# A change to a kernel

A Trainium2 kernel in raw Bass. Each change is traced through the code before it is run; then its result is given, and at the end why.

## The inputs

From the reference program:

~~~python
kernel_name = 'mk_gnn_preln_d1_gnn_r8_b86b4c'
_drawn_inputs = setup_inputs
def setup_inputs(seed: int=0):
    np.random.seed(seed)
    _w = jnp.asarray
    def _rec_inputs():
        import jax
        import jax.numpy as jnp
        _gk = jax.random.key(seed)
        x = -0.000202 + 1 * jax.random.normal(jax.random.fold_in(_gk, 1), (12500, 64), jnp.float32)
        src = jax.random.randint(jax.random.fold_in(_gk, 2), (400000,), 0, 12500, jnp.int32)
        dst = jax.random.randint(jax.random.fold_in(_gk, 3), (400000,), 0, 12500, jnp.int32)
        _o = jnp.argsort(dst, stable=True)
        src = src[_o]
        dst = dst[_o]
        return (x, src, dst)
    x, src, dst = _rec_inputs()
    def _L0_gnn_setup():
        import jax, jax.numpy as jnp
        import numpy as np
        N = 12500
        E = 150000
        D = 64
        L = 3
        key = jax.random.key(seed)
        ks = jax.random.split(key, 8)
        s = 1.0 / np.float32(np.sqrt(D))
        x = jax.random.normal(ks[0], (N, D), jnp.float32)
        edge_index = jax.random.randint(ks[1], (2, E), 0, N, dtype=jnp.int32)
        W1 = jax.random.normal(ks[2], (L, D, D), jnp.float32) * s
        b1 = jnp.zeros((L, D), jnp.float32)
        W2 = jax.random.normal(ks[3], (L, D, D), jnp.float32) * s
        b2 = jnp.zeros((L, D), jnp.float32)
        Wf = jax.random.normal(ks[4], (D, D), jnp.float32) * s
        bf = jnp.zeros((D,), jnp.float32)
        return {'x': x, 'edge_index': edge_index, 'W1': W1, 'b1': b1, 'W2': W2, 'b2': b2, 'Wf': Wf, 'bf': bf}
    _L0_gnn_all = _L0_gnn_setup()
    _L0_gnn_in = {k: v for k, v in _L0_gnn_all.items() if k in ('W1', 'b1', 'W2', 'b2', 'Wf', 'bf')}
    del _L0_gnn_all
    return {'x': x, 'src': src, 'dst': dst, 'L0_gnn_W1': _L0_gnn_in['W1'], 'L0_gnn_b1': _L0_gnn_in['b1'], 'L0_gnn_W2': _L0_gnn_in['W2'], 'L0_gnn_b2': _L0_gnn_in['b2'], 'L0_gnn_Wf': _L0_gnn_in['Wf'], 'L0_gnn_bf': _L0_gnn_in['bf']}
def setup_inputs(seed=0):
    import zlib
    import numpy as np
    out = dict(_drawn_inputs(seed))
    spreads = {'L0_gnn_b1': (0.0, 0.1), 'L0_gnn_b2': (0.0, 0.1), 'L0_gnn_bf': (0.0, 2.0)}
    factors = {'x': 119.276}
    for name, (base, spread) in spreads.items():
        noise = np.random.default_rng([zlib.crc32(name.encode()), seed]).standard_normal(out[name].shape)
        drawn = base * np.exp(spread * noise) if base else spread * noise
        out[name] = jnp.asarray(drawn.astype(out[name].dtype))
    for name, factor in factors.items():
        out[name] = (out[name] * factor).astype(out[name].dtype)
    return out
~~~

## The kernel

This version passes the check below. Parts that the changes do not touch are left out, as marked.

~~~python
from contextlib import ExitStack
import numpy as np
import concourse.bass as bass
from concourse import mybir
from concourse.alu_op_type import AluOpType as ALU
F32, F16, F8 = mybir.dt.float32, mybir.dt.float16, mybir.dt.float8e4
I32, U16, U8 = mybir.dt.int32, mybir.dt.uint16, mybir.dt.uint8
ACT = mybir.ActivationFunctionType
AX = mybir.AxisListType
ds = bass.ds
P = 128
N, D, L, E = 12500, 64, 3, 400000
KT = -(-N // P)
NP = KT * P
TAIL = N - (KT - 1) * P
HALF = NP // 2
HALF_T = KT // 2
REST = (N - (HALF_T - 1) * 2 * P) // 2
HROWS = 2
HI = 32
# ... lines 21 to 29 stand in the diff
FAN = EC // GRAN
LAST_START = (E - WIN) // GRAN
KG = 7
GROUPS = WT // KG
KINDS = 3
RK_UNIT = 16.0
COUNT_UNIT = 2.0 ** -9
WEIGHT_UNIT = 2.0 ** -6
# ... lines 38 to 43 left out
QW = P // QN
# ... lines 45 to 47 left out
COLS = 2 * WORDS + 1
PSLOTS = 2
LAG = 2
WR = 6
NB = 448
SBB = 4
SBC = NB * SBB
SBH = SBC // 2
SBT = SBC // P
SB = NP // SBC
CK = 7
CH = KT // CK
RING = 4
ROUND = 2
# ... lines 62 to 66 left out
MB = 4
BLOCKS = -(-HALF_T // MB)
# ... lines 69 to 73 left out
SCALED = 2.0 ** 10
# ... lines 75 to 81 stand in the diff
        def sb(name, shape, dt):
            return ctx.enter_context(nc.sbuf_tensor(name, shape, dt))
# ... lines 84 to 88 left out
        edges_dram = scratch("edges_dram", (E * 2,), I32)
        h0_dram = scratch("h0_dram", (NP, D), F32)
# ... lines 91 to 94 left out
        hT = sb("hT", [P, HALF], F32)
        msg = sb("msg", [P, KT, D], F32)
# ... lines 97 to 100 left out
        W1b = sb("W1b", [P, L, P], F32)
        W2b = sb("W2b", [P, L, P], F32)
        Wfb = sb("Wfb", [P, P], F32)
        b1s = sb("b1s", [P, L], F32)
# ... lines 105 to 107 left out
        ident = sb("ident", [P, P], F32)
        ident16 = sb("ident16", [P, P], F16)
        ones = sb("ones", [P, P], F32)
        row_iota = sb("row_iota", [P, P], F16)
        word_iota = sb("word_iota", [P, WORDS], F16)
        node_less = sb("node_less", [P, WT], F32)
        row_base = sb("row_base", [P, WT], F32)
# ... lines 115 to 121 left out
        good = sb("good", [P, 4], F32)
        fits = sb("fits", [P, L, 2], F32)
# ... lines 124 to 129 stand in the diff
        arena = sb("arena", [P, ARENA], U8)
        def view(at, shape, dt, rows=P):
            size = {F32: 4, I32: 4, F16: 2, U16: 2, U8: 1}[dt]
            n = size * int(np.prod(shape))
            assert at % 4 == 0 and at + n <= ARENA
            v = arena[0:rows, at:at + n].bitcast(dt)
            if len(shape) == 2:
                v = v.rearrange("p (a b) -> p a b", a=shape[0])
            if len(shape) == 3:
                v = v.rearrange("p (a b c) -> p a b c", a=shape[0], b=shape[1])
# ... lines 140 to 158 stand in the diff
        hot_c, at = view(at, [SLOTS, HW, CPITCH], F16)
        stage, at = view(at, [2, HBYTES // 2], U16)
        ctile, build_end = view(at, [2, HBYTES], U8)
        acc_high, at = view(build_end, [SB, 2, NB], F32)
        ring0, at = view(at, [RING0, CK * SBH], U8)
# ... lines 164 to 171 stand in the diff
        U, at = view(at, [SBH], F32)
        hN, at = view(at, [SBH], F32)
        V, at = view(at, [SBH], F32)
        x_t, at = view(at, [SBT, D], F32)
        out_t, at = view(at, [SBT, D], F32)
        ring_last, at = view(at, [CK * SBH], U8)
# ... lines 178 to 183 left out
        tile_h, at = view(0, [D], F32)
        tile_agg, at = view(at, [D], F32)
        tile_x, at = view(at, [D], F32)
        tile_z, at = view(at, [D], F32)
        tile_hn, at = view(at, [D], F32)
        tile_m, at = view(at, [D], F32)
        zT_g, at = view(at, [P], F32, D)
        uT_g, at = view(at, [P], F32, D)
        hT_g, at = view(at, [P], F32, D)
        vT_g, at = view(at, [P], F32, D)
        e_dst, at = view(at, [1], I32)
        e_src, at = view(at, [1], I32)
        e_to, at = view(at, [1], I32)
        e_srcf, at = view(at, [1], F32)
        e_seen, at = view(at, [1], F32)
        e_msg, at = view(at, [D], F32)
        e_agg, at = view(at, [D], F32)
        e_diag, at = view(at, [P], F32)
        e_same, at = view(at, [P], F32)
        e_before, at = view(at, [P], F32)
# ... lines 204 to 212 stand in the diff
                        "counts_stored_0", "counts_stored_1",
            "hidden0_done", "hidden0_kept", "message0_done", "message_kept",
# ... lines 215 to 222 left out
            "dst_loaded", "src_loaded", "messages", "sums", "vector", "tensor", "added")} for l in range(L)]
# ... lines 224 to 228 left out
        def link(ins, eng):
            chain[0] += 1
            ins.then_inc(s["vector_chain"], 1)
            eng.wait_ge(s["vector_chain"], chain[0])
        passed = {e: sem(f"waits_passed_{e}") for e in ("sync", "scalar", "tensor", "gpsimd")}
        def wait_alone(eng, semaphore, value):
            eng.wait_ge(semaphore, value)
            if not isinstance(value, int):
                eng.sem_inc(passed[{"SP": "sync", "Activation": "scalar", "PE": "tensor", "Pool": "gpsimd"}[eng.engine.name]], 1)
        TILE_SIGNALS = {"tensor": [3] + [6] * (L - 1) + [4], "scalar": [2] + [4] * (L - 1) + [3],
# ... lines 239 to 245 stand in the diff
            return t * each[l + 1] + KT * sum(each[:l + 1])
# ... lines 247 to 258 left out
        stacked_h0 = parts[:].rearrange("p k c -> p (k c)").bitcast(F32).rearrange("p (k w d) -> p k w d", w=2, d=D)
        key_bank = ps[:, 3, :].bitcast(F16)[:, 0:KINDS * P].rearrange("p (j c) -> p j c", j=KINDS)
# ... lines 261 to 266 stand in the diff
            return UNITS * ROUND + g * CH
        TAIL_UNITS = UNITS - FUSED
# ... lines 269 to 275 stand in the diff
        def _(sp):
            def edge_rows(a):
# ... lines 278 to 288 stand in the diff
            for r in (slice(0, D), slice(D, P)):
# ... lines 290 to 292 left out
            sp.wait_ge(s["blocks_cleared"], 3)
            for to, frm in weights:
                if to.ndim == 3 and to.shape[0] == P and frm.ndim == 2:
# ... lines 296 to 308 stand in the diff
                for d in range(2):
# ... lines 310 to 338 left out
            def load_stretch(sbase, l):
                g = sbase + (l - 1) * SB
                for c in range(CH):
                    if c >= RING:
                        wait_alone(sp, s["counts_unpacked"], chunks_before(g) + c - RING + 1)
                    elif not isinstance(g, int):
                        before = max(k for k in range(CH) if k % RING == c % RING)
                        wait_alone(sp, s["counts_unpacked"], chunks_before(g) + before + 1 - CH)
                    elif g:
                        before = max(k for k in range(CH) if k % RING == c % RING)
                        sp.wait_ge(s["counts_unpacked"], chunks_before(g) + before + 1 - CH)
                    elif c < RING0:
                        before = max(n for n in range(ROUND * UNITS) if n % RING0 == c)
# ... lines 352 to 385 stand in the diff
                sp.dma_start(tile_h, (h0_dram if l <= 0 else h_dram)[rows, :]).then_inc(gs["loaded"], 16)
                if l >= 0:
                    sp.dma_start(tile_agg, agg_dram[rows, :]).then_inc(gs["loaded"], 16)
                if l == L - 1:
                    sp.dma_start(tile_x[0:n], x[ds(i * P, n), :]).then_inc(gs["loaded"], 16)
# ... lines 391 to 400 left out
            def edges(l):
# ... lines 402 to 405 left out
                with sp.Fori(0, EDGE_CHUNKS) as c:
                    sp.dma_start(e_dst, dst[ds(c * P, P)].unsqueeze(1)).then_inc(es[l]["dst_loaded"], 16)
                    sp.dma_start(e_src, src[ds(c * P, P)].unsqueeze(1)).then_inc(es[l]["src_loaded"], 16)
                    wait_alone(sp, es[l]["added"], c * 16 + 16)
            general(sp, tile, edges)
        @block.gpsimd
# ... lines 412 to 430 stand in the diff
            nc.gpsimd.tensor_scalar(row_iota[:], row_iota[:], 1.0 / RK_UNIT, 0.0, ALU.mult, ALU.add).then_inc(
# ... lines 432 to 449 stand in the diff
                if t % KG == 0 or t < WR:
                    pool.wait_ge(s["starts_found"], t // KG + 1)
                if t >= WR:
                    pool.wait_ge(s["keys_turned"], t - WR + 1)
# ... lines 454 to 481 left out
            def edges(l):
# ... lines 483 to 485 left out
                with pool.Fori(0, EDGE_CHUNKS) as c:
# ... lines 487 to 493 left out
                    pool.indirect_dma_start(agg_dram, bass.IndirectOffsetOnAxis(ap=e_to, axis=0), e_agg, None,
                                            bounds_check=NP - 1, oob_is_err=False).then_inc(es[l]["added"], 16)
            general(pool, None, edges)
        @block.vector
# ... lines 498 to 545 stand in the diff
            link(v.tensor_tensor(tmp, tmp, var, ALU.mult), dve)
# ... lines 547 to 555 stand in the diff
                return v.tensor_tensor(out, numbers.rearrange("p (m two) -> p m two", two=2).unsqueeze(1).to_broadcast(shape),
# ... lines 557 to 616 left out
            def lower_parts(l, n):
                t = slice(n * CK, (n + 1) * CK)
                dve.wait_ge(s["scale_made"], l + 1)
                dve.wait_ge(s["upper_made"], l * CH + n + 1)
                v.scalar_tensor_tensor(parts[:, t, D:P], msg[:, t, :], scal[:, l, 5:6], parts[:, t, 0:D], ALU.mult,
                                       ALU.subtract).then_inc(s["parts_made"], 1)
# ... lines 623 to 663 left out
            def finish(l, i, w):
# ... lines 665 to 668 left out
                if l < L - 1:
                    to = halves[:, ds(i * 7 + first, n), :, :]
                    v.tensor_tensor(to, bank, b2row[:, l + 1:l + 2, :].unsqueeze(1).to_broadcast([P, n, 2, D]),
                                    ALU.add).then_inc(s["m_kept"], 1)
                    dve.wait_ge(s["m_kept"], g * 2 + w + 1)
                    v.tensor_reduce(peak[:, ds(i * 2 + w, 1)], to, AX.XYZ, ALU.max,
                                    apply_absolute_value=True).then_inc(s["peak_found"], 1)
# ... lines 676 to 686 stand in the diff
                first = before[0] < l
# ... lines 688 to 714 left out
            for k in range(BUILD * HG):
# ... lines 716 to 724 left out
                if h == 2 and u >= 0:
# ... lines 726 to 739 stand in the diff
            unpack_tail(ROUND * FUSED + 1)
# ... lines 741 to 776 left out
                dve.wait_ge(gs["loaded"], tiles_before("loaded", l, i) + TILE_SIGNALS["loaded"][l + 1])
# ... lines 778 to 792 left out
            def edges(l):
                with dve.Fori(0, EDGE_CHUNKS) as c:
# ... lines 795 to 810 left out
                    v.tensor_tensor(e_agg, e_agg, ps[:, 7, 0:D], ALU.add).then_inc(es[l]["vector"], 1)
            general(dve, tile, edges)
# ... lines 813 to 824 stand in the diff
                    act.wait_ge(s["fans_counted"], n - 1)
                for k in range(KG):
                    a.activation(sign_out[:, n % 2, k, :], fan(n)[:, k, 0:FAN], ACT.Sign, scale=-1.0,
# ... lines 828 to 835 stand in the diff
            a.activation(stat[:, 2, :], stat[:, 1, :], ACT.Sqrt).then_inc(s["root_made"], 1)
            def relate_rows(t):
# ... lines 838 to 844 stand in the diff
# ... lines 845 to 848 left out
# ... lines 849 to 858 stand in the diff
# ... lines 859 to 861 left out
                to = stage[:, h % 2, :].rearrange("p (m g two) -> p g m two", g=HI, two=2)[:, q % 2 * QW:(q % 2 + 1) * QW, :, :]
# ... lines 863 to 870 left out
            def upper_parts(l, n):
                t = slice(n * CK, (n + 1) * CK)
                if l == 1:
                    if n < CH - ROUND:
                        act.wait_ge(s["sums_done"], SBB * (FUSED + 1))
                    else:
                        act.wait_ge(s["sums_done"], SBB * UNITS)
                    act.wait_ge(s["m_kept"], 2 * (n // ROUND + 1))
                if l == 2:
                    last = SB - 1
                    if n < CH - 1:
                        act.wait_ge(s["counts_used"], used_before(last) + n + 1)
                    else:
                        act.wait_ge(s["sums_done"], (UNITS + SB) * SBB)
                    if n >= EARLY[l]:
                        act.wait_ge(s["m_kept"], 2 * l * SB)
                a.activation(parts[:, t, 0:D], msg[:, t, :], ACT.Copy, scale=scal[:, l, 5:6]).then_inc(s["upper_made"], 1)
            for k in range(BUILD * HG):
# ... lines 889 to 894 left out
# ... lines 895 to 914 stand in the diff
# ... lines 915 to 953 left out
            def tile(l, i):
# ... lines 955 to 963 left out
                if l < L - 1:
                    act.wait_ge(gs["tensor"], pe_before + (2 if l == -1 else 5))
                    a.activation(vT_g, ps[0:D, 4, 0:P], relu, bias=b1s[0:D, l + 1:l + 2]).then_inc(gs["scalar"], 1)
            general(act, tile, None)
# ... lines 968 to 973 stand in the diff
                if n >= 2:
                    pe.wait_ge(s["fans_counted"], n - 1)
# ... lines 976 to 981 left out
            def turn_keys(n):
                pe.wait_ge(windows_gathered[n % WR], 16 * (n // WR + 1))
                pe.wait_ge(s["rows_relative"], n + 1)
# ... lines 985 to 1005 stand in the diff
                for q in (2 * k, 2 * k + 1):
                    if q >= PSLOTS:
                        pe.wait_ge(s["batch_kept"], q - PSLOTS + 1)
                    for c in range(QW):
                        w = q % 2 * QW + c
                        last = t.matmul(product(q)[:, c, 0:COLS], hot_r[:, slot, w, :], hot_c8[:, slot, w, 0:COLS], start=True,
                                        stop=True)
# ... lines 1013 to 1019 stand in the diff
                if m:
                    pe.wait_ge(s["message_kept"], m)
                for c in range(min(MB, HALF_T - m * MB)):
                    last = t.matmul(ps[:, 2, c * P:(c + 1) * P], uS[:, c * P:(c + 1) * P], W2b[:, 0, :], start=True, stop=True)
                last.then_inc(s["message0_done"], 1)
# ... lines 1025 to 1033 left out
            def add_bank(u, b):
# ... lines 1035 to 1042 left out
                for c in range(ROUND):
                    pe.wait_ge(s["low_unpacked" if b < 2 else "counts_unpacked"], ROUND * u + c + 1)
                    last = multiply_chunk(u, c, b, b % 2, c == ROUND - 1)
                last.then_inc(s["sums_done"], 1)
            for k in range(BUILD * HG):
# ... lines 1048 to 1056 stand in the diff
                    add_bank(unit_of(j), h)
# ... lines 1058 to 1188 left out
~~~

## The check

Each version is built for the chip and then run in the instruction-level simulator with its race detector on. The run must end, and the outputs must be finite and agree with the reference within bounds. A version can fail by a data race, a semaphore race, a deadlock, NaN or inf, wrong values, a read of memory that it has not written, or a refusal by the build. The simulator fills memory that was never written with NaN and refuses most reads of bytes that still belong to an earlier tile.

## Change 1, to the kernel above

~~~diff
--- before.py
+++ after.py
@@ -21,9 +21,11 @@
 LP = 25
 HBYTES = LP * HI * 4
 ROWB = HROWS * HBYTES
-HSRC = 2 * HBYTES
 WIN = 128
 WT = NP // 2 // P
+EVENS = -(-WT // 2)
+def pair_at(place):
+    return 2 * place if place < EVENS else 2 * (place - EVENS) + 1
 GRAN = 16
 EP = 125
 EC = E // EP
@@ -75,7 +77,8 @@
 SCALED_LIMIT = 2.0 ** 15
 EPS = 1e-5
 LN_SUM_TO_MEAN = 1.0 / D
-CONSTANTS = 11
+CONSTANTS = 13
+X_PIECES = [(0, 3), (3, 4), (4, 7)]
 def gnn_kernel(nc, x, src, dst, W1, b1, W2, b2, Wf, bf, out):
     ctx = ExitStack()
     with ctx:
@@ -124,6 +127,7 @@
         good_i = sb("good_i", [1, 1], I32)
         row_edges = sb("row_edges", [P, BUILD * QN, QW], F16)
         key_now = sb("key_now", [P, 2, KINDS, P // 2, 2], F16)
+        keys_row = sb("keys_row", [P, 2, WIN], F16)
         rk_now = sb("rk_now", [P, WIN], F16)
         uS = sb("uS", [P, MB * P], F32)
         ARENA = 108032
@@ -140,19 +144,23 @@
             return v, at + n
         dst_t, at = view(0, [EC], I32, EP)
         src_t, at = view(at, [EC], I32, EP)
-        pk, at = view(at, [EC, 2], I32, EP)
+        pk, at = view(at, [FAN, 2 * GRAN], I32, EP)
         e1, at = view(at, [EC], I32, EP)
         e2, at = view(at, [EC], I32, EP)
-        e3, at = view(at, [EC], F32, EP)
+        shift, at = view(at, [EP], F32, EP)
+        firsts, at = view(at, [FAN], F32, EP)
         e4, at = view(at, [EC], I32, EP)
-        e5 = hT[0:EP, 0:EC]
-        pk_row = pk.bitcast(F32).rearrange("p (c f) -> p c f", f=2) if len(pk.shape) == 2 else pk.bitcast(F32)
-        pk_half = pk.rearrange("p c f -> p (c f)").bitcast(F16).rearrange("p (c f) -> p c f", f=4)
-        dst_before = msg[:].rearrange("p k d -> p (k d)").bitcast(I32)[0:EP, 0:EC]
+        e5 = hT[0:EP, 0:EC].bitcast(I32)
+        def by_units(a):
+            return a.rearrange("p (c g) -> p c g", g=GRAN)
+        pk_words = pk.rearrange("p c f -> p (c f)")
+        pk_row = pk_words.bitcast(F32).rearrange("p (c f) -> p c f", f=2 * GRAN)[:, :, 0:GRAN]
+        pk_half = pk_words.bitcast(F16).rearrange("p (c f) -> p c f", f=4 * GRAN)
+        pk_column, pk_weight = pk_half[:, :, 2 * GRAN:3 * GRAN], pk_half[:, :, 3 * GRAN:4 * GRAN]
         step = parts[:].rearrange("p k c -> p (k c)").bitcast(F32)
         scrap = row_edges[:].rearrange("p a b -> p (a b)")
         nodes = scrap.bitcast(F32)[0:EP, 0:KG * P]
-        tops = scrap.bitcast(F32)[0:EP, KG * P:KG * P + 1]
+        tops = firsts[:, 0:1]
         rises = scrap.bitcast(F32)[0:EP, KG * P + 2:KG * P + 2 + FAN + 1]
         sign_out = scrap[:, 2 * (KG * P + 4 + FAN + 1):][:, 0:2 * KG * FAN].rearrange("p (a k f) -> p a k f", a=2, k=KG)
         hot_r, at = view(0, [SLOTS, HW, P], F16)
@@ -164,8 +172,10 @@
         spread, at = view(at, [WIDE, 2, CK * SBH], U8)
         win, at = view(at, [WR, 2 * WIN], I32)
         assert at <= ARENA
-        win_row = win.rearrange("p t c -> p (t c)").bitcast(F32).rearrange("p (t c f) -> p t c f", c=WIN, f=2)
-        win_half = win.rearrange("p t c -> p (t c)").bitcast(F16).rearrange("p (t c f) -> p t c f", c=WIN, f=4)
+        win_words = win.rearrange("p t c -> p (t c)")
+        win_row = win_words.bitcast(F32).rearrange("p (t c f) -> p t c f", t=WR, f=2 * GRAN)[:, :, :, 0:GRAN]
+        win_half = win_words.bitcast(F16).rearrange("p (t c f) -> p t c f", t=WR, f=4 * GRAN)
+        win_keys = win_half[:, :, :, 2 * GRAN:4 * GRAN].rearrange("p t c (j g) -> p t j c g", j=2)
         hot_c8 = hot_c.rearrange("p h c w -> p (h c w)").bitcast(F8).rearrange(
             "p (h c b) -> p h c b", h=SLOTS, c=HW)
         zP, at = view(0, [SBC], F32)
@@ -204,9 +214,9 @@
         below, at = view(at, [P], F32)
         ps = ctx.enter_context(nc.psum_tensor("ps", [P, 8, 512], F32))
         s = {n: sem(n) for n in (
-            "dst_loaded", "src_loaded", "before_cleared", "before_loaded", "x_loaded", "weights_loaded", "blocks_cleared",
-            "constants_made", "x_padded", "tops_made", "rises_made", "steps_made", "fans_made", "fans_counted", "starts_found",
-            "low_bits_cut", "bits_scaled", "edges_packed", "edges_stored",
+            "dst_loaded", "src_loaded", "x_even_loaded", "x_odd_loaded", "weights_loaded", "blocks_cleared",
+            "constants_made", "x_padded", "shift_made", "firsts_made", "firsts_shifted", "rises_made", "steps_made", "fans_made", "fans_counted", "starts_found",
+            "columns_cut", "edges_packed", "edges_stored",
             "vector_chain", "variance_made", "root_made", "h0_made", "h0_stored", "h0_turned", "h0_kept",
             "x_centred", "squares_made", "rows_relative", "keys_turned", "keys_kept", "cols_made", "hots_made",
             "batch_multiplied", "batch_kept", "counts_turned",
@@ -239,7 +249,7 @@
                         "vector": [2] + [3] * (L - 1) + [3], "loaded": [16] + [32] * (L - 1) + [48],
                         "stored": [16] + [32] * (L - 1) + [16]}
         EDGE_CHUNKS = E // P
-        TURNS = -(-HALF_T // 4)
+        BOTH = (slice(0, 2 * EVENS), slice(2 * EVENS, KT))
         WEIGHT_LOADS = 16
         def tiles_before(kind, l, t):
             each = TILE_SIGNALS[kind]
@@ -261,6 +271,12 @@
         def product(quarter):
             bank = 4 + 2 * (quarter % PSLOTS)
             return ps[:, bank:bank + 2, :].rearrange("p two n -> p (two n)").rearrange("p (c n) -> p c n", n=PITCH)
+        SCALE_AT = 2 * BLOCKS + 2
+        def parts_at(k):
+            n = k - SCALE_AT
+            if n > 2:
+                n = n // 2 + 1 if n % 2 == 0 else 0
+            return n - 1 if 1 <= n <= CH else None
         def unit_of(j):
             return j - AHEAD if j >= AHEAD else -1
         def chunks_before(g):
@@ -269,7 +285,7 @@
         def used_before(g):
             return TAIL_UNITS + g * (CH - 1)
         def fan(n):
-            return ps[:, n % 2 * 4:n % 2 * 4 + 4, :].rearrange("p b n -> p (b n)").rearrange(
+            return ps[:, (n + 1) % 2 * 4:(n + 1) % 2 * 4 + 4, :].rearrange("p b n -> p (b n)").rearrange(
                 "p (c n) -> p c n", n=256)[:, 0:KG, :]
         block = ctx.enter_context(nc.Block())
         @block.sync
@@ -278,11 +294,18 @@
                 return a.rearrange("(p c) -> p c", p=EP)
             for r in (slice(0, 112), slice(112, EP)):
                 sp.dma_start(dst_t[r], edge_rows(dst)[r]).then_inc(s["dst_loaded"], 16)
-            sp.wait_ge(s["before_cleared"], 1)
-            for a, b in ((0, 112), (112, EP - 1)):
-                sp.dma_start(dst_before[a + 1:b + 1], edge_rows(dst)[a:b]).then_inc(s["before_loaded"], 16)
             for r in (slice(0, 112), slice(112, EP)):
                 sp.dma_start(src_t[r], edge_rows(src)[r]).then_inc(s["src_loaded"], 16)
+            whole = (WT - 1) * 2 * P
+            def pairs(a, odd):
+                return a[0:whole, :].rearrange("(k two p w) d -> two p k (w d)", two=2, p=P, w=2)[odd]
+            def last_pair(a):
+                return a[whole:N, :].rearrange("(p w) d -> p (w d)", w=2)
+            msg_rows = msg[:].rearrange("p (k w) d -> p k (w d)", w=2)
+            sp.wait_ge(s["x_padded"], 1)
+            sp.dma_start(msg_rows[:, 0:EVENS - 1, :], pairs(x, 0)).then_inc(s["x_even_loaded"], 16)
+            sp.dma_start(msg_rows[0:REST, EVENS - 1, :], last_pair(x)).then_inc(s["x_even_loaded"], 16)
+            sp.dma_start(msg_rows[:, EVENS:WT, :], pairs(x, 1)).then_inc(s["x_odd_loaded"], 16)
             weights = [(W1s[0:D], W1.rearrange("l k m -> k l m")), (W1s[D:P], W1.rearrange("l k m -> k l m")),
                        (W2s[:], W2.rearrange("l k m -> k l m")), (Wfs[:], Wf),
                        (b2row[:], b2.rearrange("l d -> (l d)").partition_broadcast(P)), (bfrow[:], bf.partition_broadcast(P))]
@@ -296,13 +319,15 @@
                     to = to.rearrange("p l d -> p (l d)")
                 with nc.allow_non_contiguous_dma(reason="192 biases"):
                     sp.dma_start(to, frm).then_inc(s["weights_loaded"], 16)
-            sp.wait_ge(s["edges_packed"], 1)
+            sp.wait_ge(s["edges_packed"], 2)
             for r in (slice(0, 112), slice(112, EP)):
-                sp.dma_start(edges_dram.rearrange("(p c) -> p c", p=EP)[r], pk.rearrange("p c f -> p (c f)")[r]).then_inc(
-                    s["edges_stored"], 16)
+                sp.dma_start(edges_dram.rearrange("(p c) -> p c", p=EP)[r], pk_words[r]).then_inc(s["edges_stored"], 16)
             sp.wait_ge(s["h0_made"], 2)
-            sp.dma_start(h0_dram.rearrange("(k p w) d -> p k (w d)", p=P, w=2),
-                         stacked_h0.rearrange("p k w d -> p k (w d)")).then_inc(s["h0_stored"], 16)
+            h0_rows = stacked_h0.rearrange("p k w d -> p k (w d)")
+            sp.dma_start(pairs(h0_dram, 0), h0_rows[:, 0:EVENS - 1, :]).then_inc(s["h0_stored"], 16)
+            sp.dma_start(h0_dram[whole:NP, :].rearrange("(p w) d -> p (w d)", w=2), h0_rows[:, EVENS - 1, :]).then_inc(
+                s["h0_stored"], 16)
+            sp.dma_start(pairs(h0_dram, 1), h0_rows[:, EVENS:WT, :]).then_inc(s["h0_stored"], 16)
             def store_counts(k):
                 sp.wait_ge(s["counts_turned"], k + 1)
                 j, h = k // HG, k % HG
@@ -352,34 +377,37 @@
                         sp.wait_ge(s["counts_unpacked"], before + 1)
                     sp.dma_start(ring(c % RING).rearrange("p (k n) -> p k n", k=CK),
                                  counts_rows[c][:, :, ds(sbase * SBH, SBH)]).then_inc(counts_loaded[c % RING], 16)
-            def load_x(sbase):
-                sp.dma_start(x_t.rearrange("p (k w) d -> p k (w d)", w=2),
-                             x[ds((sbase - 1) * SBC, SBC), :].rearrange("(k p w) d -> p k (w d)", p=P, w=2)).then_inc(
-                    s["x_again"], 16)
-            for l in range(1, L):
-                load_stretch(0, l)
-                with sp.Fori(1, SB) as i:
-                    if l == L - 1:
-                        load_x(i)
-                    load_stretch(i, l)
-                    if l == L - 1:
-                        wait_alone(sp, s["out_made"], 2 * i)
-                        sp.dma_start(out[ds((i - 1) * SBC, SBC), :].rearrange("(k p w) d -> p k (w d)", p=P, w=2),
-                                     out_t.rearrange("p (k w) d -> p k (w d)", w=2)).then_inc(s["out_stored"], 16)
-            sp.wait_ge(s["out_made"], 2 * (SB - 1))
-            last = (SB - 1) * SBC
-            pieces = [(slice(0, 6), last, P), (slice(6, 7), (WT - 1) * 2 * P, REST)]
-            for k, at, n in pieces:
-                rows = (k.stop - k.start) * 2 * n
-                sp.dma_start(x_t.rearrange("p (k w) d -> p k (w d)", w=2)[0:n, k, :],
-                             x[at:at + rows, :].rearrange("(k p w) d -> p k (w d)", p=n, w=2)).then_inc(s["x_again"], 16)
-            sp.wait_ge(s["out_made"], 2 * SB)
-            for k, at, n in pieces:
-                rows = (k.stop - k.start) * 2 * n
-                sp.dma_start(out[at:at + rows, :].rearrange("(k p w) d -> p k (w d)", p=n, w=2),
-                             out_t.rearrange("p (k w) d -> p k (w d)", w=2)[0:n, k, :]).then_inc(s["out_stored"], 16)
-            sp.wait_ge(s["out_stored"], 16 * (SB - 1 + 2))
-            sp.wait_ge(s["h0_stored"], 16)
+            def stretch_rows(a, st, piece, mine):
+                lo, hi = X_PIECES[piece]
+                place = st * KG + lo
+                mine = mine.rearrange("p (k w) d -> p k (w d)", w=2)
+                if place <= EVENS - 1 < place + hi - lo:
+                    assert hi - lo == 1
+                    return last_pair(a), mine[0:REST, lo, :]
+                odd = int(place >= EVENS)
+                k = place - odd * EVENS
+                return pairs(a, odd)[:, k:k + hi - lo, :], mine[:, lo:hi, :]
+            def load_x(st):
+                for piece in range(len(X_PIECES)):
+                    frm, to = stretch_rows(x, st, piece, x_t)
+                    sp.dma_start(to, frm).then_inc(s["x_again"], 16)
+            def store_out(st):
+                sp.wait_ge(s["out_made"], 2 * (st + 1))
+                for piece in range(len(X_PIECES)):
+                    to, frm = stretch_rows(out, st, piece, out_t)
+                    sp.dma_start(to, frm).then_inc(s["out_stored"], 16)
+            load_stretch(0, 1)
+            with sp.Fori(1, SB) as i:
+                load_stretch(i, 1)
+            load_stretch(0, 2)
+            load_x(0)
+            for st in range(1, SB):
+                load_stretch(st, 2)
+                store_out(st - 1)
+                load_x(st)
+            store_out(SB - 1)
+            sp.wait_ge(s["out_stored"], 48 * SB)
+            sp.wait_ge(s["h0_stored"], 48)
             def tile(l, i):
                 rows = ds(i * P, P)
                 n = TAIL if isinstance(i, int) else P
@@ -412,19 +440,22 @@
         def _(pool):
             for blocks in (W1b, W2b, Wfb):
                 nc.gpsimd.memset(blocks[:], 0.0).then_inc(s["blocks_cleared"], 1)
-            nc.gpsimd.memset(dst_before[0:1], 0).then_inc(s["before_cleared"], 1)
+            nc.gpsimd.memset(msg[:, 2 * EVENS - 2:2 * EVENS, :], 0.0).then_inc(s["x_padded"], 1)
             nc.gpsimd.memset(ones[:], 1.0).then_inc(s["constants_made"], 1)
-            nc.gpsimd.iota(nodes, pattern=[[2 * P, KG], [2, P]], base=0, channel_multiplier=0,
+            pool.wait_ge(s["constants_made"], 1)
+            nc.gpsimd.affine_select(out=shift, in_=ones[0:EP, 0:EP], compare_op=ALU.is_equal, fill=0.0, base=1,
+                                    pattern=[[-1, EP]], channel_multiplier=1).then_inc(s["shift_made"], 1)
+            nc.gpsimd.iota(nodes, pattern=[[4 * P, KG], [2, P]], base=0, channel_multiplier=0,
                            allow_small_or_imprecise_dtypes=True).then_inc(s["constants_made"], 1)
-            nc.gpsimd.iota(node_less[:], pattern=[[2 * P, WT]], base=0, channel_multiplier=2,
-                           allow_small_or_imprecise_dtypes=True).then_inc(s["constants_made"], 1)
-            nc.gpsimd.iota(row_base[:], pattern=[[2 * P, WT]], base=0, channel_multiplier=2,
-                           allow_small_or_imprecise_dtypes=True).then_inc(s["constants_made"], 1)
+            for a in (node_less, row_base):
+                for to, count, base in ((a[:, 0:EVENS], EVENS, 0), (a[:, EVENS:WT], WT - EVENS, 2 * P)):
+                    nc.gpsimd.iota(to, pattern=[[4 * P, count]], base=base, channel_multiplier=2,
+                                   allow_small_or_imprecise_dtypes=True).then_inc(s["constants_made"], 1)
             nc.gpsimd.iota(row_iota[:], pattern=[[1, P]], base=0, channel_multiplier=0,
                            allow_small_or_imprecise_dtypes=True).then_inc(s["constants_made"], 1)
             nc.gpsimd.iota(word_iota[:], pattern=[[1, WORDS]], base=0, channel_multiplier=0,
                            allow_small_or_imprecise_dtypes=True).then_inc(s["constants_made"], 1)
-            pool.wait_ge(s["constants_made"], 6)
+            pool.wait_ge(s["constants_made"], 8)
             nc.gpsimd.tensor_scalar(node_less[:], node_less[:], 1.0, -0.5, ALU.mult, ALU.add).then_inc(s["constants_made"], 1)
             nc.gpsimd.tensor_scalar(row_base[:], row_base[:], -HI * HROWS / RK_UNIT, 0.0, ALU.mult, ALU.add).then_inc(
                 s["constants_made"], 1)
@@ -432,18 +463,10 @@
                 s["constants_made"], 1)
             nc.gpsimd.affine_select(out=ident[:], in_=ones[:], compare_op=ALU.is_equal, fill=0.0, base=0,
                                     pattern=[[-1, P]], channel_multiplier=1).then_inc(s["constants_made"], 1)
-            pool.wait_ge(s["constants_made"], 10)
+            pool.wait_ge(s["constants_made"], 12)
             nc.gpsimd.tensor_copy(ident16[:], ident[:]).then_inc(s["constants_made"], 1)
-            pool.wait_ge(s["constants_made"], CONSTANTS)
-            pool.wait_ge(s["rises_made"], 1)
-            nc.gpsimd.memset(msg[:, KT - 2:KT, :], 0.0).then_inc(s["x_padded"], 1)
-            pool.wait_ge(s["x_padded"], 1)
-            msg_rows = msg[:].rearrange("p (k w) d -> p k (w d)", w=2)
-            whole = (HALF_T - 1) * 2 * P
-            pool.dma_start(msg_rows[:, 0:HALF_T - 1, :], x[0:whole, :].rearrange("(k p w) d -> p k (w d)", p=P, w=2)).then_inc(
-                s["x_loaded"], 16)
-            pool.dma_start(msg_rows[0:REST, HALF_T - 1, :], x[whole:N, :].rearrange("(p w) d -> p (w d)", w=2)).then_inc(
-                s["x_loaded"], 16)
+            pool.wait_ge(s["columns_cut"], 1)
+            nc.gpsimd.tensor_copy(pk_column, by_units(e5)).then_inc(s["edges_packed"], 1)
             pool.wait_ge(s["edges_stored"], 32)
             nc.gpsimd.memset(hot_c[:, :, :, WORDS:WORDS + 1].bitcast(U16), 0x38).then_inc(s["constants_made"], 1)
             def gather(t):
@@ -498,48 +521,58 @@
         def _(dve):
             v = nc.vector
             dve.wait_ge(s["dst_loaded"], 32)
-            v.tensor_copy(tops, dst_t[:, 0:1]).then_inc(s["tops_made"], 1)
-            dve.wait_ge(s["before_loaded"], 32)
+            v.tensor_copy(firsts, by_units(dst_t)[:, :, 0]).then_inc(s["firsts_made"], 1)
             dve.wait_ge(s["constants_made"], CONSTANTS)
             link(v.memset(rises[:, FAN:FAN + 1], float(FAN)), dve)
-            v.tensor_tensor(rises[:, 0:FAN], dst_t.rearrange("p (c g) -> p c g", g=GRAN)[:, :, 0],
-                            dst_before.rearrange("p (c g) -> p c g", g=GRAN)[:, :, 0], ALU.subtract).then_inc(
-                s["rises_made"], 1)
-            dve.wait_ge(s["tops_made"], 1)
-            for n in range(GROUPS):
-                v.tensor_scalar(step[0:EP, n * KG * P:(n + 1) * KG * P], nodes, float(2 * P * KG * n), tops, ALU.add,
-                                ALU.is_gt).then_inc(s["steps_made"], 1)
+            dve.wait_ge(s["firsts_made"], 1)
+            def node_steps(n):
+                places = range(n * KG, (n + 1) * KG)
+                for run in ([p for p in places if p < EVENS], [p for p in places if p >= EVENS]):
+                    if run:
+                        a, b = run[0], run[-1] + 1
+                        last = v.tensor_scalar(step[0:EP, a * P:b * P], nodes[:, 0:(b - a) * P], float(2 * P * pair_at(a)), tops,
+                                               ALU.add, ALU.is_gt)
+                last.then_inc(s["steps_made"], 1)
+            node_steps(0)
+            dve.wait_ge(s["firsts_shifted"], 1)
+            v.tensor_tensor(rises[:, 0:FAN], firsts, ps[0:EP, 0, 0:FAN], ALU.subtract).then_inc(s["rises_made"], 1)
+            for n in range(1, GROUPS):
+                node_steps(n)
             dve.wait_ge(s["src_loaded"], 32)
-            v.tensor_scalar(e1, src_t, 3, None, ALU.bitwise_and).then_inc(s["low_bits_cut"], 1)
-            v.tensor_scalar(e2, src_t, 4, None, ALU.bitwise_and).then_inc(s["low_bits_cut"], 1)
-            v.tensor_scalar(e3, src_t, float(HSRC), None, ALU.is_ge)
-            link(v.tensor_scalar(e4, src_t, 8, None, ALU.logical_shift_right), dve)
-            link(v.scalar_tensor_tensor(pk_half[:, :, 2], e3, -float(LP), e4, ALU.mult, ALU.add), dve)
-            link(v.tensor_scalar(e4, src_t, 3, HI - 1, ALU.logical_shift_right, ALU.bitwise_and), dve)
-            link(v.scalar_tensor_tensor(e5, e3, float(HI), e4, ALU.mult, ALU.add), dve)
-            link(v.scalar_tensor_tensor(pk_row[:, :, 0], dst_t, float(HI * HROWS), e5, ALU.mult, ALU.add), dve)
-            dve.wait_ge(s["bits_scaled"], 2)
-            v.tensor_tensor(pk_half[:, :, 3], e1.bitcast(F32), e2.bitcast(F32), ALU.mult).then_inc(s["edges_packed"], 1)
-            for n in range(GROUPS):
+            v.tensor_scalar(e5, src_t, 9, None, ALU.logical_shift_right).then_inc(s["columns_cut"], 1)
+            link(v.tensor_scalar(e4, src_t, 3, HI * HROWS - 1, ALU.logical_shift_right, ALU.bitwise_and), dve)
+            v.scalar_tensor_tensor(pk_row, by_units(dst_t), float(HI * HROWS), by_units(e4), ALU.mult, ALU.add)
+            v.tensor_scalar(e1, src_t, 3, None, ALU.bitwise_and)
+            link(v.tensor_scalar(e2, src_t, 4, None, ALU.bitwise_and), dve)
+            link(v.tensor_scalar(e2.bitcast(F32), e2, 32.0 * 255 / 4, 32.0, ALU.mult, ALU.add), dve)
+            v.scalar_tensor_tensor(pk_weight, by_units(e1), 0.25, by_units(e2.bitcast(F32)), ALU.add, ALU.mult).then_inc(
+                s["edges_packed"], 1)
+            def find_starts(n):
                 t = slice(n * KG, (n + 1) * KG)
                 dve.wait_ge(s["fans_counted"], n + 1)
                 link(v.scalar_tensor_tensor(start_f[:, t], signs[:, t], 0.5, rows_before[:, t], ALU.mult, ALU.add), dve)
                 link(v.tensor_scalar(start_f[:, t], start_f[:, t], FAN / 2 - FAN - 1.0, 0.0, ALU.add, ALU.max), dve)
                 v.tensor_scalar(start_i[:, t], start_f[:, t], float(LAST_START), None, ALU.min).then_inc(s["starts_found"], 1)
-            dve.wait_ge(s["x_loaded"], 32)
+            for n in range(3):
+                find_starts(n)
             sq = parts[:].rearrange("p k c -> p (k c)").bitcast(F32).rearrange("p (k d) -> p k d", d=D)
             mean, var, inv, tmp = (stat[:, j, :] for j in range(4))
-            link(v.tensor_reduce(mean, msg[:], AX.X, ALU.add), dve)
-            link(v.tensor_scalar(mean, mean, LN_SUM_TO_MEAN, None, ALU.mult), dve)
-            both = (slice(0, HALF_T), slice(HALF_T, KT))
-            for t in both:
-                v.tensor_tensor(msg[:, t, :], msg[:, t, :], mean[:, t].unsqueeze(2).to_broadcast([P, HALF_T, D]),
+            for w, (t, loaded, count) in enumerate(zip(BOTH, ("x_even_loaded", "x_odd_loaded"), (32, 16))):
+                n = t.stop - t.start
+                dve.wait_ge(s[loaded], count)
+                link(v.tensor_reduce(mean[:, t], msg[:, t, :], AX.X, ALU.add), dve)
+                link(v.tensor_scalar(mean[:, t], mean[:, t], LN_SUM_TO_MEAN, None, ALU.mult), dve)
+                v.tensor_tensor(msg[:, t, :], msg[:, t, :], mean[:, t].unsqueeze(2).to_broadcast([P, n, D]),
                                 ALU.subtract).then_inc(s["x_centred"], 1)
-            for w, t in enumerate(both):
+            for n in range(3, 5):
+                find_starts(n)
+            for w, t in enumerate(BOTH):
                 dve.wait_ge(s["squares_made"], w + 1)
                 last = v.tensor_reduce(var[:, t], sq[:, t, :], AX.X, ALU.add)
             link(last, dve)
             v.tensor_scalar(var, var, LN_SUM_TO_MEAN, EPS, ALU.mult, ALU.add).then_inc(s["variance_made"], 1)
+            for n in range(5, GROUPS):
+                find_starts(n)
             dve.wait_ge(s["root_made"], 1)
             link(v.reciprocal(inv, inv), dve)
             link(v.tensor_tensor(tmp, inv, inv, ALU.mult), dve)
@@ -547,9 +580,9 @@
             link(v.tensor_scalar(tmp, tmp, -0.5, 1.5, ALU.mult, ALU.add), dve)
             link(v.tensor_tensor(inv, inv, tmp, ALU.mult), dve)
             h0 = parts[:].rearrange("p k c -> p (k c)").bitcast(F32).rearrange("p (k d) -> p k d", d=D)
-            for t in both:
+            for t in BOTH:
                 v.scalar_tensor_tensor(h0[:, t, :], msg[:, t, :], 0.0,
-                                       inv[:, t].unsqueeze(2).to_broadcast([P, HALF_T, D]), ALU.max,
+                                       inv[:, t].unsqueeze(2).to_broadcast([P, t.stop - t.start, D]), ALU.max,
                                        ALU.mult).then_inc(s["h0_made"], 1)
             def compare_keys(out, numbers, width, key):
                 shape = [P, HW, width // 2, 2]
@@ -676,11 +709,11 @@
                 else:
                     to, old = (a.rearrange("p (k w) d -> p k w d", w=2)[:, first:first + n, :, :] for a in (out_t, x_t))
                     if w == 0 and not (isinstance(i, int) and i == 0):
-                        dve.wait_ge(s["out_stored"], 16 * i)
+                        dve.wait_ge(s["out_stored"], 48 * i)
                     v.tensor_tensor(to, bank, bfrow[:].unsqueeze(1).unsqueeze(1).to_broadcast([P, n, 2, D]),
                                     ALU.add).then_inc(s["m_kept"], 1)
                     dve.wait_ge(s["m_kept"], g * 2 + w + 1)
-                    dve.wait_ge(s["x_again"], 16 * i + (32 if isinstance(i, int) and i == SB - 1 else 16))
+                    dve.wait_ge(s["x_again"], 48 * i + 48)
                     v.tensor_tensor(to, to, old, ALU.add).then_inc(s["out_made"], 1)
             def stretch(l, i, before, last=False):
                 read_sums(*before)
@@ -726,14 +759,14 @@
                     unpack_high(ROUND * u + 1)
                 if h == 3 and 0 <= unit_of(j + 1) < FUSED:
                     unpack_low(ROUND * unit_of(j + 1))
-                if k >= 2 and k % 2 == 0 and k // 2 - 1 < BLOCKS:
+                if k >= 3 and k % 2 == 1 and k // 2 - 1 < BLOCKS:
                     keep_message(k // 2 - 1)
-                if k == 2 * BLOCKS:
+                if k == SCALE_AT - 1:
                     find_peak(0, BLOCKS, BLOCKS)
-                if k == 2 * BLOCKS + 1:
+                if k == SCALE_AT:
                     make_scale(0)
-                if k >= 2 * BLOCKS + 2 and k % 2 == 0 and (k - 2 * BLOCKS - 2) // 2 < CH:
-                    lower_parts(0, (k - 2 * BLOCKS - 2) // 2)
+                if parts_at(k) is not None:
+                    lower_parts(0, parts_at(k))
             for k in range(BUILD * HG - LAG, BUILD * HG):
                 turn_counts(k)
             unpack_tail(ROUND * FUSED)
@@ -813,12 +846,8 @@
         @block.scalar
         def _(act):
             a = nc.scalar
-            act.wait_ge(s["low_bits_cut"], 1)
-            a.activation(e1.bitcast(F32), e1, ACT.Copy, scale=32.0, bias=8.0).then_inc(s["bits_scaled"], 1)
-            act.wait_ge(s["low_bits_cut"], 2)
-            a.activation(e2.bitcast(F32), e2, ACT.Copy, scale=255.0 / 4, bias=1.0).then_inc(s["bits_scaled"], 1)
             act.wait_ge(s["constants_made"], CONSTANTS)
-            for n in range(GROUPS):
+            def count_fans(n):
                 t = slice(n * KG, (n + 1) * KG)
                 act.wait_ge(s["fans_made"], n + 1)
                 if n >= 2:
@@ -828,8 +857,9 @@
                                  bias=node_less[:, n * KG + k:n * KG + k + 1], accum_out=signs[:, n * KG + k:n * KG + k + 1])
                 a.copy(rows_before[:, t], fan(n)[:, :, FAN]).then_inc(s["fans_counted"], 1)
             squares = parts[:].rearrange("p k c -> p (k c)").bitcast(F32).rearrange("p (k d) -> p k d", d=D)
-            for w in range(2):
-                t = slice(w * HALF_T, (w + 1) * HALF_T)
+            for n in range(GROUPS):
+                count_fans(n)
+            for w, t in enumerate(BOTH):
                 act.wait_ge(s["x_centred"], w + 1)
                 a.activation(squares[:, t, :], msg[:, t, :], ACT.Square).then_inc(s["squares_made"], 1)
             act.wait_ge(s["variance_made"], 1)
@@ -838,7 +868,8 @@
                 act.wait_ge(windows_gathered[t % WR], 16 * (t // WR + 1))
                 if t:
                     act.wait_ge(s["keys_turned"], t)
-                a.activation(rk_now[:], win_row[:, t % WR, :, 0], ACT.Identity, scale=1.0 / RK_UNIT,
+                a.copy(keys_row[:].rearrange("p j (c g) -> p j c g", g=GRAN), win_keys[:, t % WR, :, :, :])
+                a.activation(by_units(rk_now[:]), win_row[:, t % WR, :, :], ACT.Identity, scale=1.0 / RK_UNIT,
                              bias=row_base[:, t:t + 1]).then_inc(s["rows_relative"], 1)
             def keep_keys(t, u):
                 if t:
@@ -849,10 +880,10 @@
             relate_rows(0)
             keep_keys(0, 0)
             keep_keys(0, 1)
-            for n in range(TURNS):
-                w = min(4, HALF_T - 4 * n) * P
-                act.wait_ge(s["h0_turned"], n + 1)
-                a.copy(hT[:, n * 4 * P:n * 4 * P + w], ps[:, 4 + n % 2, 0:w]).then_inc(s["h0_kept"], 1)
+            def keep_h0(m):
+                n = min(MB, HALF_T - m * MB) * P
+                act.wait_ge(s["h0_turned"], m + 1)
+                a.copy(hT[:, m * MB * P:m * MB * P + n], ps[:, 1, 0:n]).then_inc(s["h0_kept"], 1)
             act.wait_ge(s["weights_loaded"], 16 * WEIGHT_LOADS)
             def keep_batch(q):
                 h = q // 2
@@ -895,20 +926,23 @@
                 keep_batch(2 * k)
                 keep_batch(2 * k + 1)
                 if k % 2 == 0 and k // 2 < BLOCKS:
+                    keep_h0(k // 2)
+                if k == 1:
+                    act.wait_ge(s["weights_loaded"], 16 * WEIGHT_LOADS)
+                if k % 2 == 1 and k // 2 < BLOCKS:
                     m, n = k // 2, min(MB, HALF_T - k // 2 * MB) * P
                     act.wait_ge(s["hidden0_done"], m + 1)
                     if m:
                         act.wait_ge(s["message0_done"], m)
-                    a.activation(uS[:, 0:n], ps[:, m % 2, 0:n], ACT.Relu, bias=b1s[:, 0:1]).then_inc(s["hidden0_kept"], 1)
+                    a.activation(uS[:, 0:n], ps[:, 0, 0:n], ACT.Relu, bias=b1s[:, 0:1]).then_inc(s["hidden0_kept"], 1)
                 if h in (1, 3) and j < BUILD - 1:
                     keep_keys(j + 1, h // 2)
-                if k >= 2 * BLOCKS + 2 and k % 2 == 0 and (k - 2 * BLOCKS - 2) // 2 < CH:
-                    n = (k - 2 * BLOCKS - 2) // 2
-                    if n == 0:
+                if parts_at(k) is not None:
+                    if parts_at(k) == 0:
                         act.wait_ge(s["message_kept"], BLOCKS)
                         act.wait_ge(s["scale_made"], 1)
-                        act.wait_ge(s["h0_stored"], 16)
-                    upper_parts(0, n)
+                        act.wait_ge(s["h0_stored"], 48)
+                    upper_parts(0, parts_at(k))
             keep_sums(FUSED - 1, SBB - 1, (SBB - 1) % 2)
             for b in range(SBB):
                 keep_sums(FUSED, b, b)
@@ -968,6 +1002,9 @@
         @block.tensor
         def _(pe):
             t = nc.tensor
+            pe.wait_ge(s["shift_made"], 1)
+            pe.wait_ge(s["firsts_made"], 1)
+            t.matmul(ps[0:EP, 0, 0:FAN], shift, firsts, start=True, stop=True).then_inc(s["firsts_shifted"], 1)
             pe.wait_ge(s["rises_made"], 1)
             for n in range(GROUPS):
                 pe.wait_ge(s["steps_made"], n + 1)
@@ -985,21 +1022,20 @@
                 if n:
                     pe.wait_ge(s["keys_kept"], 2 * n)
                 t.transpose(key_bank[:, 0, :], rk_now[:], ident16[:])
-                for j in (2, 3):
-                    last = t.transpose(key_bank[:, j - 1, :], win_half[:, n % WR, :, j], ident16[:])
+                for j in range(2):
+                    last = t.transpose(key_bank[:, 1 + j, :], keys_row[:, j, :], ident16[:])
                 last.then_inc(s["keys_turned"], 1)
             turn_keys(0)
-            pe.wait_ge(s["h0_made"], 2)
-            for n in range(TURNS):
-                if n >= 2:
-                    pe.wait_ge(s["h0_kept"], n - 1)
-                for j in range(min(4, HALF_T - 4 * n)):
-                    last = t.transpose(ps[:, 4 + n % 2, j * P:(j + 1) * P],
-                                       stacked_h0[:, 4 * n + j, :, :].rearrange("p w d -> p (w d)"), ident[:])
+            pe.wait_ge(s["constants_made"], CONSTANTS + 1)
+            def turn_h0(m):
+                if m == 0:
+                    pe.wait_ge(s["h0_made"], 2)
+                else:
+                    pe.wait_ge(s["h0_kept"], m)
+                for c in range(min(MB, HALF_T - m * MB)):
+                    last = t.transpose(ps[:, 1, c * P:(c + 1) * P],
+                                       stacked_h0[:, MB * m + c, :, :].rearrange("p w d -> p (w d)"), ident[:])
                 last.then_inc(s["h0_turned"], 1)
-            pe.wait_ge(s["weights_loaded"], 16 * WEIGHT_LOADS)
-            pe.wait_ge(s["constants_made"], CONSTANTS + 1)
-            pe.wait_ge(s["h0_kept"], TURNS)
             def multiply_group(k):
                 slot = k % SLOTS
                 pe.wait_ge(s["hots_made"], k + 1)
@@ -1013,7 +1049,12 @@
                     last.then_inc(s["batch_multiplied"], 1)
             def make_hidden(m):
                 n = min(MB, HALF_T - m * MB) * P
-                t.matmul(ps[:, m % 2, 0:n], W1b[:, 0, :], hT[:, m * MB * P:m * MB * P + n], start=True, stop=True).then_inc(
+                if m == 0:
+                    pe.wait_ge(s["weights_loaded"], 16 * WEIGHT_LOADS)
+                else:
+                    pe.wait_ge(s["hidden0_kept"], m)
+                pe.wait_ge(s["h0_kept"], m + 1)
+                t.matmul(ps[:, 0, 0:n], W1b[:, 0, :], hT[:, m * MB * P:m * MB * P + n], start=True, stop=True).then_inc(
                     s["hidden0_done"], 1)
             def make_message(m):
                 pe.wait_ge(s["hidden0_kept"], m + 1)
@@ -1048,9 +1089,11 @@
                 j, h = k // HG, k % HG
                 multiply_group(k)
                 if k % 2 == 0 and k // 2 < BLOCKS:
+                    turn_h0(k // 2)
+                if k % 2 == 1 and k // 2 < BLOCKS:
                     make_hidden(k // 2)
-                if k % 2 == 1 and k // 2 < BLOCKS:
-                    make_message(k // 2)
+                if k % 2 == 0 and 1 <= k // 2 <= BLOCKS:
+                    make_message(k // 2 - 1)
                 if h == 1 and j < BUILD - 1:
                     turn_keys(j + 1)
                 if unit_of(j) >= 0:
~~~

### Trace

1. Hunks in order.
 - `HSRC` goes; `EVENS` and `pair_at` arrive. `CONSTANTS` 11→13. `X_PIECES` arrives.
 - `keys_row` is new (512 B per partition). `pk` becomes `[FAN, 2*GRAN]`, `e3` becomes `shift` and `firsts`, `e5` becomes I32, and `dst_before` goes. The `win` views are regrouped.
 - Semaphores: `shift_made`, `firsts_made`, `firsts_shifted`, `columns_cut`, `x_even_loaded`, `x_odd_loaded`.
 - `fan(n)` swaps PSUM halves. `parts_at` and `SCALE_AT` arrive.
 - SP: x loads, three h0 stores, static stretches for layer 2 with three x/out pieces each.
 - Pool: constants, shift matrix, column copy.
 - Vector: starts, packing and layer norm reordered.
 - Scalar: `count_fans`, `keys_row` copy, `keep_h0`, hidden in bank 0.
 - Tensor: shift matmul, `turn_h0` in bank 1, hidden and message one step later.

2. Numbers: KT=98, WT=HALF_T=49, EVENS=25, EC=3200, FAN=200, GROUPS=7, BLOCKS=13, CH=14, SB=7, REST=106.

3. Do the constants reach 13? `ones` 1, `nodes` 2, four iotas 6, `row_iota` 7, `word_iota` 8. The wait is 8. Two scalings, the `row_iota` scaling and `ident` give 12, `ident16` 13, and the `hot_c` memset 14 = `CONSTANTS + 1`. Closed.

4. Does the shift matmul replace `dst_before`? `shift[p,i]` is 1 where 1+p-i=0, so output row i is `firsts[i-1]` and row 0 is 0. The old buffer held the previous row and a zero row 0. K=M=125 and N=200 fit one bank. The values are at most 12499 times a single 1.0. Tensor waits `shift_made` and `firsts_made`; Vector waits `firsts_shifted`. Pool's producers of `shift` and the constants wait on nothing from Vector, so no cycle arises. Bank 0 is next written by `fan(1)`; `pe.wait_ge(s["rises_made"], 1)` precedes even `fan(0)` (banks 4-7). Closed.

5. Are fan banks free for later users? `fan(5)` holds banks 0-3 and `fan(6)` 4-7. `turn_keys(0)` writes bank 3 after `rows_relative`, which Scalar gives after all `count_fans`. Products in 4-7 wait for `hots_made`, after Vector's waits on `fans_counted` up to 7. Closed.

6. Node order. `nodes` now steps 4P per place. Group 3 holds places 21..27: run 21..24 has base 256*42, run 25..27 base 256*pair_at(25)=256. The iotas for `node_less` and `row_base` give 512k for 25 places and 256+512k for 24. They agree.

7. Do the source keys follow the same order? Column is `src>>9` (0..24); the row adds `(src>>3)&63`, whose bit 5 is bit 8 of src, the pair's parity. Half*25+column is therefore the place: pair 1 goes to place 25, pair 48 to place 24. x rows sit in `msg` by the same places, and REST rows land in place 24, where `memset(msg[:, 48:50])` pads. `x_padded` orders the memset before the loads. The weight (e1+0.25)*(e2*2040+32) equals the old (32e1+8)*(63.75e2+1). Closed.

8. Packed layout. A unit is 32 words: bytes 0-63 rows, 64-95 columns, 96-127 weights. `pk_half` slices 32:48 and 48:64 match. A window of 256 words is 8 units, and `win_half[..., 32:64]` splits as j,g. `keys_row` lines j=0,1 feed `key_bank` 1 and 2 as the old 2 and 3 did. The gather's lines are left out; `GRAN` stays the start unit and a row keeps 6400 words.

9. Who orders `pk`? Pool writes columns after `columns_cut`; Vector writes rows and weights, in disjoint bytes. SP waits for `edges_packed` 2. The `pk_row` write carries no increment but is ahead of the weight write on Vector, whose queue the Trainium skill's PSUM page calls strict FIFO, with the DRAIN between operations. `e4` is linked before its read; `e1` lies before the linked `e2`; the in-place `e2` is linked twice. `e5` in `hT` is read by Pool before the gathers, and `keep_h0` comes after the first gather through `rows_relative`. Closed.

10. `keys_row` reuse: Scalar waits `keys_turned` t before rewriting it. Tensor waits `rows_relative`, whose increment follows the copy on Scalar's FIFO queue. `win` slots are reused after `keys_turned`, which now implies Scalar's reads. Closed.

11. Layer norm. Vector waits 32 for the two even loads and 16 for the odd one. Slices 0:50 and 50:98 are used on both engines. Squares overwrite `step` only after Scalar passed `fans_made` 7. `find_starts(3..4)` needs only counts that Scalar makes before any square; 5 and 6 likewise. No cycle.

12. The loop by hand.
 - k=0: Tensor turns block 0 into bank 1; Scalar keeps it.
 - k=1: Tensor waits `h0_kept` 1 and writes bank 0; Scalar keeps `uS`.
 - k=2: Tensor turns block 1 after `h0_kept` 1, then makes message 0 after `hidden0_kept` 1.
 - k=3: Vector keeps message 0; Tensor writes bank 0 after `hidden0_kept` 1; Scalar rewrites `uS` after `message0_done` 1.
 - k=24: block 12 turned. k=25: hidden 12. k=26: message 12. k=27: kept, then the peak. k=28: scale.
 Each wait points to an earlier k, or to an earlier place in the same k. Closed.

13. `parts_at`: k=29→0, 30→1, 32→2, 34→3, ..., 54→13; 31 and 33 give None. All 14 appear once, in order. The old order made chunk 1 at 30 and chunk n at 28+2n; only chunk 0 moved, and the first unit needs chunks 0 and 1 together. `AHEAD` is left out, but a unit cannot become ready later than before. Banks 0 and 1 are used by sums only once parts exist, after k=25.

14. h0 stores: three DMAs, 24+1+24 places, the middle one of 256 rows. Scalar waits 48 before overwriting `parts`. Closed.

15. Output stage. Stretch 3 has places 21-23, 24 and 25-27; piece (3,4) takes `last_pair` with 106 rows. Stretch 6 has k 17..23. `load_x(st)` follows `store_out(st-1)`, which waits `out_made` 2*st, so `x_t` has been read. Vector waits `x_again` 48i+48 and `out_stored` 48i; no later load or store can be in flight to fill either count early. `load_x(st)` precedes `load_stretch(st+1)`, during which stretch st finishes, so no cycle. Final wait 336 = 48*7.

16. Space. The arena's edge part ends at 51200+25600+500+800+12800 = 90900, below 108032. `keys_row` adds 512 B outside it; the full SBUF total cannot be formed because allocations are left out.

17. Forecast: a pass. The riskiest new access is `keys_row` shared by Scalar and Tensor, closed by `act.wait_ge(s["keys_turned"], t)` and `pe.wait_ge(s["rows_relative"], n + 1)`. What remains open is space and left-out lines tied to the old node order.

Verdict before the run: it passes the check (chance of passing: 83 in 100).

### Result

The version passed the check. It also gave the right result on a Trainium2 chip.

## Why change 1 passed

A near version deadlocked:

~~~text
DeadlockException: Deadlock detected!
simulate(): machine quiescent with 6 timeline(s) still parked — deadlock:
  Core 0: DVE waits for ACT, ACT waits for DVE.
  The program has branches, so an instruction said to be still to come may never run.
  Core 0: DVE is stuck at I-2705 (TensorScalarPtr, kernel.py:652): upper_made (Sem146) is 3 and must be >= 14. ACT I-6612 (Activation, kernel.py:916) would add 1, but comes 5 instructions after I-6606, where ACT is stuck; 121 more instructions would add to it.
[cut]
~~~

From that version to this one:

~~~diff
--- before.py
+++ after.py
@@ -274,5 +274,7 @@
         SCALE_AT = 2 * BLOCKS + 2
         def parts_at(k):
-            n = k - SCALE_AT if k <= SCALE_AT + 2 else (k - SCALE_AT + 2) // 2 if (k - SCALE_AT) % 2 == 0 else CH
+            n = k - SCALE_AT
+            if n > 2:
+                n = n // 2 + 1 if n % 2 == 0 else 0
             return n - 1 if 1 <= n <= CH else None
         def unit_of(j):
~~~

The place that could most easily have broken is the new chunk schedule `parts_at`, which Scalar and Vector both call. `lower_parts` waits for `upper_made` to reach `l * CH + n + 1`, so the chunks must come in rising order, each made by Scalar before Vector needs its count.

In the near version, for odd k above `SCALE_AT + 2` the expression gave `CH`, and `return n - 1 if 1 <= n <= CH else None` turned that into chunk 13. At k=31 Scalar made chunk 13 after chunks 0 and 1, so `upper_made` stood at 3. Vector, at its own k=31, asked for 13+1=14. The message shows exactly this: "upper_made (Sem146) is 3 and must be >= 14". It also says ACT waits for DVE, so the missing increments never came. Which semaphore holds ACT is cut from the message.

The passing version uses `n = n // 2 + 1 if n % 2 == 0 else 0`. Odd offsets above 2 give 0, hence `None`. k=29 gives chunk 0, k=30 chunk 1, k=32 chunk 2, and k=54 chunk 13: 14 chunks, each once. The deciding rule is in the code: a counting wait for n+1 needs n+1 increments that do not depend on what the waiter does after that wait. The message confirms it.

The trace in hindsight. The forecast was right. Step 13 decided it: "31 and 33 give None" is the exact point where the near version hung, and its map up to "54→13" recounts correctly. Step 9 leans partly on the DRAIN, which the Trainium skill's VectorE page says is no data-visibility fence; the linked `e2` operations after the `pk_row` write close that point better. Step 8 rested on the left-out gather, step 13 on the unprinted `AHEAD`, step 16 on unprinted allocations, and step 17 on left-out lines tied to node order. The passing build, the simulator and the correct chip result settle these doubts for this version.

To carry over. When a change rewrites a helper that maps loop trips to chunk numbers for two engines, evaluate it on skipped trips as well as used ones, and check that its "nothing to do" value falls outside the accepted range, since a counting wait needs the chunks in order.
